# A change to a kernel

A Trainium2 kernel in Tile. Each change is traced through the code before it is run; then its result is given, and at the end why.

## The inputs

From the reference program:

~~~python
kernel_name = 'mk_hybrid_d2_jaxref_r8_a6b881'
~~~

The reference program's inputs, by name, type and shape:

~~~text
L0_attn_a_x: float32 [2, 1024, 128]
L0_attn_a_Wq: float32 [128, 128]
L0_attn_a_bq: float32 [128]
L0_attn_a_Wk: float32 [128, 128]
L0_attn_a_bk: float32 [128]
L0_attn_a_Wv: float32 [128, 128]
L0_attn_a_bv: float32 [128]
L0_attn_a_Wo: float32 [128, 128]
L0_attn_a_bo: float32 [128]
L0_attn_b_wqk: float32 [128, 128]
L0_attn_b_wov: float32 [128, 128]
L0_ffn_gate_w: float32 [8, 128]
L0_ffn_w1: float32 [8, 128, 128]
L0_ffn_b1: float32 [8, 128]
L0_ffn_w2: float32 [8, 128, 128]
L0_ffn_b2: float32 [8, 128]
L0_ffn_w3: float32 [8, 128, 128]
L0_ffn_b3: float32 [8, 128]
L0_ffn_sw1: float32 [256, 128]
L0_ffn_sw2: float32 [256, 128]
L0_ffn_sw3: float32 [128, 256]
L1_attn_a_Wq: float32 [128, 128]
L1_attn_a_bq: float32 [128]
L1_attn_a_Wk: float32 [128, 128]
L1_attn_a_bk: float32 [128]
L1_attn_a_Wv: float32 [128, 128]
L1_attn_a_bv: float32 [128]
L1_attn_a_Wo: float32 [128, 128]
L1_attn_a_bo: float32 [128]
L1_attn_a_pos_emb: float32 [1, 8, 125]
L1_attn_b_qA: float32 [4, 4, 4]
L1_attn_b_qS: float32 [4, 32, 32]
L1_attn_b_qb: float32 [128]
L1_attn_b_kA: float32 [4, 4, 4]
L1_attn_b_kS: float32 [4, 32, 32]
L1_attn_b_kb: float32 [128]
L1_attn_b_vA: float32 [4, 4, 4]
L1_attn_b_vS: float32 [4, 32, 32]
L1_attn_b_vb: float32 [128]
L1_attn_b_oA: float32 [4, 4, 4]
L1_attn_b_oS: float32 [4, 32, 32]
L1_attn_b_ob: float32 [128]
L1_attn_b_g1: float32 [128]
L1_attn_b_b1: float32 [128]
L1_attn_b_g2: float32 [128]
L1_attn_b_b2: float32 [128]
L1_ffn_Wqkv: float32 [6, 128, 3072]
L1_ffn_q_scale: float32 [6, 64]
L1_ffn_k_scale: float32 [6, 64]
L1_ffn_Wo: float32 [6, 1024, 128]
L1_ffn_ln_g: float32 [6, 128]
L1_ffn_ln_b: float32 [6, 128]
L1_ffn_W1: float32 [6, 128, 682]
L1_ffn_b1: float32 [6, 682]
L1_ffn_W2: float32 [6, 341, 128]
L1_ffn_b2: float32 [6, 128]
~~~

## The kernel

This version passes the check below. Parts that the changes do not touch are left out, as marked.

~~~python
import math
from contextlib import ExitStack
import numpy as np
import concourse.bass as bass
import concourse.tile as tile
from concourse import mybir
from concourse.bass import ds, ts
F32 = mybir.dt.float32
BF16 = mybir.dt.bfloat16
AF = mybir.ActivationFunctionType
ALU = mybir.AluOpType
AX = mybir.AxisListType
PSUM = bass.MemoryType.PSUM
P = 128
B, N, D = 2, 1024, 128
T = B * N
NBLK = T // 512
EPS = 1e-5
NEG = -1e30
HEADS, DH, WIN = 16, 8, 64
E = 8
DEPTH, LH, LD, LW = 6, 16, 64, 32
INNER = LH * LD
DI = int(D * 4 * 2 / 3)
QK_SCALE = 8.0
XW = N + 4
NT = N // P
EARLY = ("attn_a0", "ffn0", "attn_b0", "ffn0", "attn_a1")
# ... lines 29 to 34 stand in the diff
        self.cpool = ctx.enter_context(tc.tile_pool(name="const", bufs=1))
        self.small = ctx.enter_context(tc.tile_pool(name="small", bufs=4))
        self.lnp = ctx.enter_context(tc.tile_pool(name="lnp", bufs=2))
        self.xt = [self.cpool.tile([P, 512], F32, tag=f"xt{i}", name=f"xt{i}") for i in range(NBLK)]
        self.ident = self.load("ident", [P, P])
        self.eps = self.cpool.tile([P, 1], F32, tag="eps", name="eps")
        self.nc.gpsimd.memset(self.eps, EPS)
    def load(self, name, shape, pool=None, src=None, eng=None, tag=None):
        pool = pool or self.cpool
        w = pool.tile(shape, F32, tag=tag or name, name=f"{name}_sb")
        (eng or self.nc.sync).dma_start(w, self.t[name] if src is None else src)
        return w
    def load_rows(self, name, n, pool):
        return self.load(name, [P, n], pool, self.t[name].partition_broadcast(P))
    def load_early(self, pool):
        t = self.t
        def get(name):
            return self.load(name, list(t[name].shape), pool)
        self.w = {n: get(n) for n in ("a0", "a0_mask", "f0", "f0_sel", "b0", "b0_mask", "a1")}
        self.w["a0_bv"] = self.load_rows("a0_bv", D, pool)
        self.w["a1_rows"] = self.load_rows("a1_rows", 3 * D, pool)
    def read_x(self):
        nc = self.nc
        with self.tc.tile_pool(name="rx", bufs=2) as sb, self.tc.tile_pool(
            name="rxp", bufs=2, space=PSUM
        ) as ps:
            for b in range(NBLK):
                xn = sb.tile([P, 4, P], F32, tag="xn", name=f"xin{b}")
                nc.sync.dma_start(xn, self.t["x"][ts(b, 512), :].rearrange("(c p) d -> p c d", p=P))
                tp = ps.tile([P, 4, P], F32, tag="tp", name=f"xinp{b}")
                for c in range(4):
                    nc.tensor.transpose(tp[:, c, :], xn[:, c, :], self.ident)
                nc.scalar.copy(self.xt[b], tp.rearrange("p c d -> p (c d)"))
    def write_x(self):
        nc = self.nc
        with self.tc.tile_pool(name="wx", bufs=2) as sb, self.tc.tile_pool(
            name="wxp", bufs=2, space=PSUM
        ) as ps:
            for b in range(NBLK):
                tp = ps.tile([P, 4, P], F32, tag="tp", name=f"xoutp{b}")
                for c in range(4):
                    nc.tensor.transpose(tp[:, c, :], self.xt[b][:, ts(c, P)], self.ident)
                xn = sb.tile([P, 4, P], F32, tag="xn", name=f"xout{b}")
                nc.vector.tensor_copy(xn, tp)
# ... lines 79 to 87 stand in the diff
        mv = self.small.tile([P, 4, 2], F32, tag="ln_mv", name=f"ln_mv_{key}")
        for c in range(4):
            nc.vector.bn_stats(st[:, c, :], tp[:, c, :])
            nc.vector.bn_aggr(mv[:, c, :], st[:, c, :])
        rs = self.small.tile([P, 4], F32, tag="ln_rs", name=f"ln_rs_{key}")
        if by_exp:
            nc.scalar.activation(rs, mv[:, :, 1], AF.Ln, bias=self.eps)
            nc.scalar.activation(rs, rs, AF.Exp, scale=-0.5)
        else:
            nc.scalar.activation(rs, mv[:, :, 1], AF.Sqrt, bias=self.eps)
            nc.vector.reciprocal(rs, rs)
        xn = self.lnp.tile([P, 4, P], F32, tag="ln_xn", name=f"ln_xn_{key}")
        for c in range(4):
            nc.vector.tensor_scalar(
# ... lines 102 to 110 stand in the diff
        if gain is None:
            nc.scalar.copy(dst, flat)
        else:
            nc.scalar.activation(dst, flat, AF.Identity, bias=bias, scale=gain)
    def to_psum(self, ps, tag, src, name, n=4):
        tp = ps.tile([P, 4, P], F32, tag=tag, name=name)
        for c in range(n):
            self.nc.tensor.transpose(tp[:, c, :], src(c), self.ident)
        return tp
    def attn_a0(self, key):
        nc, tc = self.nc, self.tc
        scale = 1.0 / math.sqrt(DH)
        with ExitStack() as ctx:
            wp = ctx.enter_context(tc.tile_pool(name="a0w", bufs=1))
            sb = ctx.enter_context(tc.tile_pool(name="a0s", bufs=2))
            ps = ctx.enter_context(tc.tile_pool(name="a0ps", bufs=2, space=PSUM))
            wp2 = ctx.enter_context(tc.tile_pool(name="a0av", bufs=1, space=PSUM))
            w, bv, mask = self.w["a0"], self.w["a0_bv"], self.w["a0_mask"]
            wqk = w[:, 0:1024].rearrange("p (s g e) -> p s g e", s=2, g=4)
            wv = w[:, 1024:1152]
            wo = w[:, 1152:1664].rearrange("p (g e) -> p g e", g=4)
            bqk = w[:, 1664:1672].rearrange("p (s g) -> p s g", s=2)
            bo = w[:, 1672:1673]
            def blk(b, k):
                return slice(WIN + 512 * k, WIN + 512 * (k + 1))
            xn, qT, kT, v = [], [], [], []
            for b in range(B):
                xn.append(wp.tile([P, WIN + N], F32, tag=f"xn{b}", name=f"a0xn{b}"))
                qT.append(wp.tile([P, 4, N], F32, tag=f"q{b}", name=f"a0q{b}"))
                kT.append(wp.tile([P, 4, WIN + N], F32, tag=f"k{b}", name=f"a0k{b}"))
                v.append(wp.tile([P, N // WIN, D], F32, tag=f"v{b}", name=f"a0v{b}"))
                nc.gpsimd.memset(xn[b][:, 0:WIN], 0.0)
                nc.gpsimd.memset(kT[b][:, :, 0:WIN], 0.0)
            for b in range(B):
                for k in range(2):
                    self.norm(self.xt[2 * b + k], xn[b][:, blk(b, k)], ps, f"{key}_{b}_{k}")
                    for g in range(4):
                        pq = ps.tile([P, 512], F32, tag="sc", name=f"a0pq{b}{k}{g}", bufs=4)
                        nc.tensor.matmul(pq, wqk[:, 0, g, :], xn[b][:, blk(b, k)], start=True, stop=True)
                        nc.scalar.activation(
                            qT[b][:, g, ts(k, 512)], pq, AF.Identity, bias=bqk[:, 0, g : g + 1]
                        )
                        pk = ps.tile([P, 512], F32, tag="sc", name=f"a0pk{b}{k}{g}", bufs=4)
                        nc.tensor.matmul(pk, wqk[:, 1, g, :], xn[b][:, blk(b, k)], start=True, stop=True)
                        nc.vector.tensor_scalar(
                            kT[b][:, g, blk(b, k)], pk, bqk[:, 1, g : g + 1], None, ALU.add
                        )
                    for c4 in range(2 * k, 2 * k + 2):
                        pv = ps.tile([P, 4, D], F32, tag="sc", name=f"a0pv{b}{c4}", bufs=4)
                        for c in range(4):
                            nc.tensor.matmul(
                                pv[:, c, :], xn[b][:, ds(WIN * (4 * c4 + c), 2 * WIN)], wv,
                                start=True, stop=True,
                            )
                        nc.vector.tensor_tensor(
                            v[b][:, ts(c4, 4), :], pv, bv[:, None, :].to_broadcast([P, 4, D]), ALU.add
# ... lines 167 to 170 left out
            for b in range(B):
                for k in range(2):
                    oT = sb.tile([P, 4, 512], F32, tag="oT", name=f"a0oT{b}{k}")
                    for a in range(4 * k, 4 * k + 4):
                        self.chunk_attention(b, a, qT[b], kT[b], v[b], oT[:, :, ts(a - 4 * k, P)], avs[a % 2], mask, scale, sb, ps)
                    y = ps.tile([P, 512], F32, tag="tp", name=f"a0y{b}{k}")
                    for g in range(4):
                        nc.tensor.matmul(y, wo[:, g, :], oT[:, g, :], start=(g == 0), stop=(g == 3))
                    x = self.xt[2 * b + k]
                    nc.vector.scalar_tensor_tensor(x, y, bo, x, ALU.add, ALU.add)
    def chunk_attention(self, b, a, qT, kT, v, oT, av, mask, scale, sb, ps):
        nc = self.nc
        pr = sb.tile([P, 16, P], F32, tag="pr", name=f"a0pr{b}{a}")
        mx = self.small.tile([P, 16], F32, tag="mx16", name=f"a0mx{b}{a}")
        scs = [ps.tile([P, 4, P], F32, tag="sc", name=f"a0sc{b}{a}{j}", bufs=4) for j in range(4)]
        for g in range(4):
            for c in range(2):
                t0 = P * a + WIN * c
                for j in range(4):
                    rows = slice(32 * j, 32 * j + DH)
                    nc.tensor.matmul(
                        scs[j][ts(c, WIN), g, :], qT[rows, g, ds(t0, WIN)], kT[rows, g, ds(t0, 2 * WIN)],
                        start=True, stop=True,
                    )
        for j in range(4):
            s, m = pr[:, ts(j, 4), :], mx[:, ts(j, 4)]
            src = scs[j]
            if a == 0:
                nc.vector.tensor_tensor(s, src, mask[:, None, :].to_broadcast([P, 4, P]), ALU.add)
                src = s
            nc.vector.tensor_reduce(m, src, AX.X, ALU.max)
            nc.vector.tensor_tensor(s, src, m[:, :, None].to_broadcast([P, 4, P]), ALU.subtract)
        nc.scalar.activation(pr, pr, AF.Exp, scale=scale)
        sm = self.small.tile([P, 16], F32, tag="sm16", name=f"a0sm{b}{a}")
        nc.vector.tensor_reduce(sm, pr, AX.X, ALU.add)
        nc.vector.reciprocal(sm, sm)
        nc.gpsimd.tensor_tensor(pr, pr, sm[:, :, None].to_broadcast([P, 16, P]), ALU.mult)
        pT = []
        for j in range(4):
            tp = self.to_psum(ps, "tp", lambda g: pr[:, 4 * j + g, :], f"a0tp{b}{a}{j}")
            t = sb.tile([P, 4, P], F32, tag="pT", name=f"a0pT{b}{a}{j}", bufs=6)
            nc.scalar.copy(t, tp)
            pT.append(t)
        for g in range(4):
            for c in range(2):
                for j in range(4):
                    nc.tensor.matmul(
                        av[ds(32 * j, DH), g, ts(c, WIN)], v[:, 2 * a + c, ts(4 * g + j, DH)],
                        pT[j][:, g, ts(c, WIN)], start=True, stop=True,
# ... lines 220 to 329 stand in the diff
            cp = ctx.enter_context(tc.tile_pool(name="b0c", bufs=1))
            sb = ctx.enter_context(tc.tile_pool(name="b0s", bufs=2))
            ps = ctx.enter_context(tc.tile_pool(name="b0ps", bufs=2, space=PSUM))
            wqk, wov = self.w["b0"][:, 0:D], self.w["b0"][:, D : 2 * D]
            causal = self.w["b0_mask"]
            xn = [cp.tile([P, N], F32, tag=f"xn{b}", name=f"b0xn{b}") for b in range(B)]
            qT = [cp.tile([P, N], F32, tag=f"q{b}", name=f"b0q{b}") for b in range(B)]
            xw = [cp.tile([P, N // P, D], F32, tag=f"xw{b}", name=f"b0xw{b}") for b in range(B)]
            for b in range(B):
                for k in range(2):
                    x = xn[b][:, ts(k, 512)]
                    self.norm(self.xt[2 * b + k], x, ps, f"{key}_{b}_{k}")
                    pq = ps.tile([P, 512], F32, tag="tp", name=f"b0pq{b}{k}")
                    nc.tensor.matmul(pq, wqk, x, start=True, stop=True)
                    nc.scalar.copy(qT[b][:, ts(k, 512)], pq)
                    pw = ps.tile([P, 4, D], F32, tag="tp", name=f"b0pw{b}{k}")
                    for c in range(4):
                        nc.tensor.matmul(pw[:, c, :], x[:, ts(c, P)], wov, start=True, stop=True)
                    nc.vector.tensor_copy(xw[b][:, ts(k, 4), :], pw)
            for b in range(B):
                for i in range(N // P):
                    n = P * (i + 1)
                    sc = ps.tile([P, N], F32, tag="sc", name=f"b0sc{b}{i}")
                    for c in range(0, n, 512):
                        m = min(512, n - c)
                        nc.tensor.matmul(
                            sc[:, ds(c, m)], qT[b][:, ts(i, P)], xn[b][:, ds(c, m)], start=True, stop=True
                        )
                    nc.vector.tensor_tensor(sc[:, ts(i, P)], sc[:, ts(i, P)], causal, ALU.add)
                    mx = self.small.tile([P, 1], F32, tag="bmx", name=f"b0mx{b}{i}")
                    nc.vector.tensor_reduce(mx, sc[:, 0:n], AX.X, ALU.max, negate=True)
                    pr = sb.tile([P, N], F32, tag="pr", name=f"b0pr{b}{i}")
                    sm = self.small.tile([P, 1], F32, tag="bsm", name=f"b0sm{b}{i}")
                    nc.scalar.activation(pr[:, 0:n], sc[:, 0:n], AF.Exp, bias=mx, accum_out=sm)
                    nc.vector.reciprocal(sm, sm)
                    y = ps.tile([P, D], F32, tag="y", name=f"b0y{b}{i}", bufs=1)
                    for c in range(0, i + 1, 4):
                        m = min(4, i + 1 - c)
                        tp = self.to_psum(ps, "tp", lambda j: pr[:, ts(c + j, P)], f"b0tp{b}{i}{c}", m)
                        pT = sb.tile([P, 4, P], F32, tag="pT", name=f"b0pT{b}{i}{c}", bufs=3)
                        nc.vector.tensor_copy(pT[:, 0:m, :], tp[:, 0:m, :])
# ... lines 371 to 374 left out
                    o = sb.tile([P, D], F32, tag="o", name=f"b0o{b}{i}")
                    nc.vector.tensor_scalar(o, y, sm, None, ALU.mult)
                    tp = ps.tile([P, 4, P], F32, tag="tp", name=f"b0to{b}{i}")
                    nc.tensor.transpose(tp[:, 0, :], o, self.ident)
                    x = self.xt[2 * b + i // 4][:, ts(i % 4, P)]
                    nc.vector.tensor_tensor(x, tp[:, 0, :], x, ALU.add)
    def pair_dots(self, sb, qkv, key):
        nc = self.nc
        dots = sb.tile([P, 2, 2, P], F32, tag="dots", name=f"dots_{key}", bufs=1)
        for s in range(2):
            for t in range(2):
                pd = sb.tile([P, 8, P], F32, tag="pd", name=f"pd_{key}_{s}{t}")
                nc.gpsimd.tensor_tensor(
                    pd, qkv[:, ts(s, 8), 0:D], qkv[:, ts(t, 8), D : 2 * D], ALU.mult
                )
                nc.vector.tensor_reduce(
                    dots[:, s, t, :], pd.rearrange("p c (h d) -> p (c h) d", d=DH), AX.X, ALU.add
                )
        return dots
    def pair_mix(self, sb, qkv, weight, key):
        nc = self.nc
        out = sb.tile([P, 16, D], F32, tag="mix", name=f"mix_{key}", bufs=1)
        def split(x):
            return x.rearrange("p c (h d) -> p c h d", d=DH)
        for s in range(2):
            part = sb.tile([P, 8, D], F32, tag="pd", name=f"part_{key}_{s}")
            dst = out[:, ts(s, 8), :]
            for t, (eng, to) in enumerate(((nc.vector, dst), (nc.gpsimd, part))):
                wt = weight(s, t).rearrange("p (c h) -> p c h", h=HEADS)
                eng.tensor_tensor(
                    split(to), split(qkv[:, ts(t, 8), 2 * D : 3 * D]),
                    wt[:, :, :, None].to_broadcast([P, 8, HEADS, DH]), ALU.mult,
                )
            nc.vector.tensor_tensor(dst, dst, part, ALU.add)
        return out
    def attn_a1(self, key):
        nc, tc = self.nc, self.tc
        scale = 1.0 / DH**0.5
        with ExitStack() as ctx:
            cp = ctx.enter_context(tc.tile_pool(name="a1c", bufs=1))
            sb = ctx.enter_context(tc.tile_pool(name="a1s", bufs=2))
            ps = ctx.enter_context(tc.tile_pool(name="a1ps", bufs=2, space=PSUM))
            w, rows = self.w["a1"], self.w["a1_rows"]
            wqkv, wo, bq, bo = w[:, 0:384], w[:, 384:512], w[:, 512:513], w[:, 513:514]
            emb, heads = w[:, 514:517], w[:, 517:533]
            pe = cp.tile([P, 3, HEADS], F32, tag="pe", name="a1pe")
            nc.gpsimd.tensor_tensor(
                pe, emb[:, :, None].to_broadcast([P, 3, HEADS]),
                heads[:, None, :].to_broadcast([P, 3, HEADS]), ALU.mult,
            )
            qkv = cp.tile([P, 16, 3 * D], F32, tag="qkv", name="a1qkv")
            li = cp.tile([P, 3, 16, HEADS], F32, tag="li", name="a1li")
            for k in range(NBLK):
                x = sb.tile([P, 512], F32, tag="xn", name=f"a1xn{k}")
                self.norm(self.xt[k], x, ps, f"{key}_{k}")
                pq = ps.tile([P, 512], F32, tag="pj", name=f"a1pq{k}", bufs=3)
                nc.tensor.matmul(pq, wqkv[:, 0:D], x, start=True, stop=True)
                qT = sb.tile([P, 512], F32, tag="qT", name=f"a1qT{k}")
                nc.scalar.activation(qT, pq, AF.Identity, bias=bq)
# ... lines 434 to 436 left out
                nc.scalar.copy(li[:, :, ts(k, 4), :], pl.rearrange("p c n h -> p n c h"))
                for c in range(4):
                    pj = ps.tile([P, 3 * D], F32, tag="pj", name=f"a1pj{k}{c}", bufs=3)
                    nc.tensor.matmul(pj, x[:, ts(c, P)], wqkv, start=True, stop=True)
                    nc.vector.tensor_tensor(qkv[:, 4 * k + c, :], pj, rows, ALU.add)
            dots = self.pair_dots(sb, qkv, key)
            def tl(name, n=2):
                return cp.tile([P, n, P], F32, tag=name, name=f"a1{name}")
            gate = cp.tile([P, 2, 2, P], F32, tag="gate", name="a1gate")
            nc.scalar.activation(gate, dots, AF.Sigmoid, scale=scale)
            l0, l1, l2 = (li[:, n].rearrange("p (s c) h -> p s (c h)", s=2) for n in range(3))
            d1, d2, pos, over, f0, f1 = (tl(n) for n in ("d1", "d2", "pos", "over", "f0", "f1"))
            nc.vector.tensor_tensor(d1, l1, l0, ALU.subtract)
            nc.vector.tensor_tensor(d2, l2, l1, ALU.subtract)
            nc.vector.tensor_tensor(pos, gate[:, :, 0, :], gate[:, :, 1, :], ALU.add)
            nc.vector.tensor_scalar(over, pos, -1.0, 0.0, ALU.add, ALU.max)
            nc.vector.tensor_scalar_min(pos, pos, 1.0)
            nc.vector.tensor_tensor(f1, d1, gate[:, :, 1, :], ALU.mult)
            nc.vector.tensor_tensor(f1, f1, l0, ALU.add)
            nc.vector.tensor_tensor(f0, d1, pos, ALU.mult)
            nc.vector.tensor_tensor(over, d2, over, ALU.mult)
            nc.vector.tensor_tensor(f0, f0, over, ALU.add)
            nc.vector.tensor_tensor(f0, f0, l0, ALU.add)
            for t, f in enumerate((f0, f1)):
                nc.vector.scalar_tensor_tensor(f, dots[:, :, t, :], scale, f, ALU.mult, ALU.add)
            nc.vector.tensor_tensor(f0, f0, f1, ALU.subtract)
            pr = cp.tile([P, 2, 2, P], F32, tag="pr", name="a1pr")
            nc.scalar.activation(pr[:, 0], f0, AF.Sigmoid)
            nc.scalar.activation(pr[:, 1], f0, AF.Sigmoid, scale=-1.0)
            mix = self.pair_mix(sb, qkv, lambda s, t: pr[:, t, s, :], key)
            for k in range(NBLK):
                tp = self.to_psum(ps, "tp", lambda c: mix[:, 4 * k + c, :], f"a1to{k}")
                oT = sb.tile([P, 512], F32, tag="qT", name=f"a1oT{k}")
                nc.scalar.copy(oT, tp.rearrange("p c t -> p (c t)"))
                y = ps.tile([P, 512], F32, tag="pj", name=f"a1y{k}", bufs=3)
                nc.tensor.matmul(y, wo, oT, start=True, stop=True)
                nc.vector.scalar_tensor_tensor(self.xt[k], y, bo, self.xt[k], ALU.add, ALU.add)
    def attn_b1(self, key):
# ... lines 475 to 478 left out
        with ExitStack() as ctx:
            cp = ctx.enter_context(tc.tile_pool(name="b1c", bufs=1))
            sb = ctx.enter_context(tc.tile_pool(name="b1s", bufs=2))
            ps = ctx.enter_context(tc.tile_pool(name="b1ps", bufs=2, space=PSUM))
            rows = self.load_rows("b1_rows", 3 * D, cp)
            col = self.load("b1_cols", [P, 5], cp)
            fa = self.load("b1_a", [P, 4, 4, 4], cp)
            fs = self.load("b1_s", [P, 4, 4, 32], cp)
            w = cp.tile([P, 4, 4, 32], F32, tag="w", name="b1w")
            for n in range(4):
                to = w if n == 0 else sb.tile([P, 4, 4, 32], F32, tag="wn", name=f"b1w{n}")
                nc.gpsimd.tensor_tensor(
                    to, fa[:, :, n, :, None].to_broadcast([P, 4, 4, 32]),
                    fs[:, :, n, None, :].to_broadcast([P, 4, 4, 32]), ALU.mult,
                )
                if n:
                    nc.gpsimd.tensor_tensor(w, w, to, ALU.add)
            wf = w.rearrange("p m j l -> p (m j l)")
            qn = []
            qkv = cp.tile([P, 16, 3 * D], F32, tag="qkv", name="b1qkv")
            for k in range(NBLK):
                x = sb.tile([P, 512], F32, tag="xn", name=f"b1xn{k}")
                self.norm(self.xt[k], x, ps, f"{key}_{k}")
                xq = cp.tile([P, 512], F32, tag=f"qn{k}", name=f"b1qn{k}")
                self.norm(x, xq, ps, f"{key}_{k}q", col[:, 0:1], col[:, 1:2])
                qn.append(xq)
                for c in range(4):
# ... lines 506 to 510 left out
                    nc.vector.tensor_tensor(qkv[:, 4 * k + c, :], pj, rows, ALU.add)
            qk = qkv[:, :, 0 : 2 * D]
            nc.scalar.activation(qk, qk, AF.Relu)
            dots = self.pair_dots(sb, qkv, key)
            for s in range(2):
                for t in range(2):
                    both = float(sn[s]) * float(sn[t]) + float(cs[s]) * float(cs[t])
                    nc.vector.tensor_scalar_mul(dots[:, s, t, :], dots[:, s, t, :], both)
            z = cp.tile([P, 2, P], F32, tag="z", name="b1z")
            nc.vector.tensor_tensor(z, dots[:, :, 0, :], dots[:, :, 1, :], ALU.add)
            nc.vector.tensor_scalar_max(z, z, 1e-6)
            nc.vector.reciprocal(z, z)
            for t in range(2):
                nc.vector.tensor_tensor(dots[:, :, t, :], dots[:, :, t, :], z, ALU.mult)
            mix = self.pair_mix(sb, qkv, lambda s, t: dots[:, s, t, :], key)
            for k in range(NBLK):
                tp = self.to_psum(ps, "tp", lambda c: mix[:, 4 * k + c, :], f"b1to{k}")
                nc.vector.tensor_tensor(qn[k], tp.rearrange("p c t -> p (c t)"), qn[k], ALU.add)
                o = sb.tile([P, 512], F32, tag="xn", name=f"b1o{k}")
                self.norm(qn[k], o, ps, f"{key}_{k}o", col[:, 2:3], col[:, 3:4])
                y = ps.tile([P, 512], F32, tag="pj", name=f"b1y{k}", bufs=3)
                nc.tensor.matmul(y, wf[:, 3 * D : 4 * D], o, start=True, stop=True)
                nc.vector.scalar_tensor_tensor(o, y, col[:, 4:5], o, ALU.add, ALU.add)
                nc.gpsimd.tensor_tensor(self.xt[k], self.xt[k], o, ALU.add)
# ... lines 535 to 540 stand in the diff
        self.small, self.ident = net.small, net.ident
        nc = self.nc
        def pool(name, bufs, **kw):
            return ctx.enter_context(self.tc.tile_pool(name=f"{name}_{key}", bufs=bufs, **kw))
        cp = pool("f1c", 1)
        self.wp = pool("f1w", 2)
        self.qp = pool("f1q", 2)
        self.sp = pool("f1s", 2)
        self.hp = pool("f1h", 2)
        self.ps = pool("f1ps", 2, space=PSUM)
        self.pj = pool("f1pj", 4, space=PSUM)
        self.cols = net.load("f1_cols", [P, DEPTH, 9], cp)
        mask = net.load("band", [P, 2, 64], cp)
        self.wide = cp.tile([P, 2, 512], BF16, tag="wide", name=f"wide_{key}")
        nc.vector.tensor_copy(
            self.wide.rearrange("p n (h k) -> p n h k", k=64),
            mask[:, :, None, :].to_broadcast([P, 2, 8, 64]),
        )
        self.identb = cp.tile([P, P], BF16, tag="identb", name=f"identb_{key}")
        nc.vector.tensor_copy(self.identb, self.ident)
        self.least = cp.tile([P, 2], F32, tag="least", name=f"least_{key}")
        nc.gpsimd.memset(self.least[:, 0:1], 1e-24)
        nc.gpsimd.memset(self.least[:, 1:2], -1e-24)
        self.x = [
            [cp.tile([P, XW], F32, tag=f"x{b}{n}", name=f"x_{key}_{b}{n}") for n in range(2)]
            for b in range(B)
        ]
        for b in range(B):
            for x in self.x[b]:
                nc.gpsimd.memset(x[64:128, 0:1], 0.0)
        self.w = {}
        self.rot = {}
        self.st = {}
    def run(self):
        nc, net = self.nc, self.net
        self.load_layer(0)
        for b in range(B):
            for k in range(2):
                src = self.hp.tile([P, 512], F32, tag="fxn", name=f"xn_{self.key}_{b}_{k}")
                net.norm(net.xt[2 * b + k], src, self.ps, f"{self.key}_{b}_{k}")
                x = self.x[b][0]
                nc.vector.tensor_copy(x[0:64, ts(k, 512)], src[0:64, :])
                nc.vector.tensor_copy(x[64:128, ds(1 + 512 * k, 512)], src[64:128, :])
        EngineType = mybir.EngineType
        with self.tc.manual_schedule(
            engines={EngineType.PE, EngineType.Activation, EngineType.DVE, EngineType.Pool}
        ):
            nc.scalar.preload_act_table_set(LN_EXP)
            self.turns()
        for b in range(B):
            for k in range(2):
                dst = net.xt[2 * b + k]
                for lo, col in ((0, 0), (64, 1)):
                    rows = slice(lo, lo + 64)
                    nc.vector.tensor_tensor(
                        dst[rows, :], dst[rows, :], self.x[b][0][rows, ds(col + 512 * k, 512)], ALU.add
                    )
    def turns(self):
        last = DEPTH * B * NT
        for n in range(-2, last + 6):
            def do(stage, m, *args):
                if 0 <= m < last:
# ... lines 603 to 625 left out
    def load_layer(self, i):
        nc, t, key = self.nc, self.t, self.key
        w = {}
        w["qkv"] = self.wp.tile([P, 3 * INNER], F32, tag="wqkv", name=f"wqkv_{key}_{i}")
        for c in range(3):
            nc.sync.dma_start(w["qkv"][:, ts(c, INNER)], t["Wqkv"][i, :, ts(c, INNER)])
        w["qks"] = self.wp.tile([P, 4 * LD], F32, tag="qks", name=f"qks_{key}_{i}")
        nc.sync.dma_start(w["qks"], t["qk_scale"][i : i + 1, :].partition_broadcast(P))
        w["o"] = self.wp.tile([P, 8, D], F32, tag="wo", name=f"wo_{key}_{i}")
        nc.sync.dma_start(w["o"], t["Wo"][i].rearrange("(c p) e -> p c e", p=P))
        w["1"] = self.wp.tile([P, 2 * DI], F32, tag="w1", name=f"w1_{key}_{i}", bufs=1)
        nc.sync.dma_start(w["1"], t["W1"][i])
        w["2"] = self.wp.tile([P, 3, D], F32, tag="w2", name=f"w2_{key}_{i}", bufs=1)
# ... lines 639 to 641 left out
    def load_rotary(self, i, half):
        nc = self.nc
        rot = self.wp.tile([P, 4, 4 * LD], F32, tag=f"rot{half}", name=f"rot_{self.key}_{i}_{half}", bufs=1)
        nc.sync.dma_start(rot, self.t["rotary"][:, ts(half, 4), :])
        nc.gpsimd.tensor_tensor(
            rot, rot, self.w[i]["qks"][:, None, :].to_broadcast([P, 4, 4 * LD]), ALU.mult
# ... lines 648 to 650 left out
    def place(m):
        return m // (B * NT), m // NT % B, m % NT
    def name(self, m):
        return "{}_{}_{}_{}".format(self.key, *self.place(m))
# ... lines 655 to 657 left out
        key, half = self.name(m), [P, LH, LD // 2]
# ... lines 659 to 663 left out
        st = self.st[m]
# ... lines 665 to 681 left out
        nc, st, key = self.nc, self.st[m], self.name(m)
# ... lines 683 to 689 left out
        nc, st = self.nc, self.st[m]
        rn = self.small.tile([P, 32], F32, tag="rn", name=f"rn_{self.name(m)}")
        nc.scalar.activation(rn, st["ss"], AF.Relu, bias=self.least[:, 1:2])
        nc.scalar.activation(rn, rn, AF.Ln, bias=self.least[:, 0:1])
        nc.scalar.activation(rn, rn, AF.Exp, scale=-0.5)
# ... lines 695 to 698 left out
    def heads(self, m, s, c):
        nc, qp = self.nc, self.qp
        key, st = self.name(m), self.st[m]
# ... lines 702 to 708 left out
        tp = self.ps.tile([P, 4, P], F32, tag="tp", name=f"tqk_{key}_{s}_{c}")
# ... lines 710 to 719 left out
        key, st = self.name(m), self.st[m]
# ... lines 721 to 742 left out
    def scores(self, m):
        nc = self.nc
        key, st = self.name(m), self.st[m]
# ... lines 746 to 748 left out
        first = 1 if self.place(m)[2] == 0 else 0
# ... lines 750 to 754 left out
        for hp in range(8):
            for c in range(4):
                for j in range(2):
                    rows = slice(64 * j, 64 * j + 64)
# ... lines 759 to 767 left out
    def softmax(self, m):
        nc, key = self.nc, self.name(m)
        p3 = self.st[m]["p"].rearrange("p j h k -> p (j h) k")
        nc.scalar.activation(p3, p3, AF.Exp, scale=QK_SCALE)
# ... lines 772 to 775 left out
    def probabilities(self, m):
        nc = self.nc
        key, st = self.name(m), self.st[m]
        st["pT"] = []
        for j in range(2):
            tp = self.ps.tile([P, 4, P], F32, tag="tp", name=f"tpr_{key}_{j}")
# ... lines 782 to 788 left out
    def outputs(self, m):
        nc = self.nc
        key, st = self.name(m), self.st[m]
        av = [self.ps.tile([P, 4, P], F32, tag="big", name=f"av_{key}_{r}") for r in range(2)]
        for q in range(4):
            for c in range(4):
                for r in range(2):
                    for j in range(2):
                        rows = slice(64 * r, 64 * r + 64)
# ... lines 798 to 806 left out
    def add_to(self, dst, src, y, t0, n, bias=None):
        nc = self.nc
        for lo, col in ((0, t0), (64, 1 + t0)):
            rows = slice(lo, lo + 64)
# ... lines 811 to 819 left out
        st = self.st[m]
# ... lines 821 to 832 left out
    def gated(self, m, part):
        nc, net, hp, ps = self.nc, self.net, self.hp, self.pj
        i, b, a = self.place(m)
        key, st = self.name(m), self.st.setdefault(("f", m), {})
        x0, x1 = self.x[b]
        col, w1, w2 = self.cols[:, i, :], self.w[i]["1"], self.w[i]["2"]
        rows = list(enumerate(FFN_ROWS))
# ... lines 840 to 863 left out
def network(tc, t):
    with ExitStack() as ctx:
        net = Net(ctx, tc, t)
        net.read_x()
        with tc.tile_pool(name="early", bufs=1) as pool:
# ... lines 869 to 913 left out
def _layout(a):
    f = np.float32
    t = {"x": a["L0_attn_a_x"].reshape(T, D)}
    def spread(v):
# ... lines 918 to 929 left out
    w123 = [a[n + w].transpose(2, 0, 1).reshape(D, E * P) for w in ("w1", "w2", "w3")]
    sw3 = a[n + "sw3"].T.reshape(2, P, D).transpose(1, 0, 2).reshape(P, 2 * D)
    desc = np.tile(np.arange(E, 0, -1, dtype=f), (P, 1))
# ... lines 933 to 936 left out
    sel = np.zeros((4, 32, 2, E, D), f)
# ... lines 938 to 967 left out
    b1 = a["L1_ffn_b1"]
# ... lines 969 to 997 left out
~~~

## The check

Each version is built for the chip and then run in the instruction-level simulator with its race detector on. The run must end, and the outputs must be finite and agree with the reference within bounds. A version can fail by a data race, a semaphore race, a deadlock, NaN or inf, wrong values, a read of memory that it has not written, or a refusal by the build. The simulator fills memory that was never written with NaN and refuses most reads of bytes that still belong to an earlier tile. Tile gives a tile its slot at its first write; tiles of one tag take their slots in the order in which the code first writes them, while other ready work may be reordered; a deadlock over slots is found when the kernel is built.

## Change 1, to the kernel above

~~~diff
--- before.py
+++ after.py
@@ -29,6 +29,9 @@
 LATE = ("ffn1", "attn_b1", "ffn1")
 LN_EXP = "natural_log_exp_and_others"
 FFN_ROWS = (P, P, DI - 2 * P)
+ORDERED = {
+    mybir.EngineType.PE, mybir.EngineType.Activation, mybir.EngineType.DVE, mybir.EngineType.Pool,
+}
 class Net:
     def __init__(self, ctx, tc, t):
         self.tc, self.nc, self.t = tc, tc.nc, t
@@ -79,9 +82,9 @@
                 nc.sync.dma_start(self.t["out"][ts(b, 512), :].rearrange("(c p) d -> p c d", p=P), xn)
     def norm(self, src, dst, ps, key, gain=None, bias=None):
         self.norm_out(self.norm_in(src, ps, key), dst, ps, key, gain, bias)
-    def norm_in(self, src, ps, key, tag="tp", by_exp=False):
-        nc = self.nc
-        tp = ps.tile([P, 4, P], F32, tag=tag, name=f"ln_in_{key}")
+    def norm_in(self, src, ps, key, tag="tp", by_exp=False, bufs=None):
+        nc = self.nc
+        tp = ps.tile([P, 4, P], F32, tag=tag, name=f"ln_in_{key}", bufs=bufs)
         for c in range(4):
             nc.tensor.transpose(tp[:, c, :], src[:, ts(c, P)], self.ident)
         st = self.small.tile([P, 4, 6], F32, tag="ln_st", name=f"ln_st_{key}")
@@ -102,9 +105,9 @@
                 xn[:, c, :], tp[:, c, :], mv[:, c, 0:1], rs[:, c : c + 1], ALU.subtract, ALU.mult
             )
         return xn
-    def norm_out(self, xn, dst, ps, key, gain=None, bias=None, tag="tp"):
-        nc = self.nc
-        tq = ps.tile([P, 4, P], F32, tag=tag, name=f"ln_out_{key}")
+    def norm_out(self, xn, dst, ps, key, gain=None, bias=None, tag="tp", bufs=None):
+        nc = self.nc
+        tq = ps.tile([P, 4, P], F32, tag=tag, name=f"ln_out_{key}", bufs=bufs)
         for c in range(4):
             nc.tensor.transpose(tq[:, c, :], xn[:, c, :], self.ident)
         flat = tq.rearrange("p c d -> p (c d)")
@@ -220,110 +223,10 @@
                     )
         nc.scalar.copy(oT, av)
     def ffn0(self, key):
-        nc, tc = self.nc, self.tc
-        NT = T // P
         with ExitStack() as ctx:
-            cp = ctx.enter_context(tc.tile_pool(name=f"f0c_{key}", bufs=1))
-            sb = ctx.enter_context(tc.tile_pool(name=f"f0s_{key}", bufs=3))
-            ps = ctx.enter_context(tc.tile_pool(name=f"f0ps_{key}", bufs=4, space=PSUM))
-            w, wsel = self.w["f0"], self.w["f0_sel"]
-            w123 = w[:, 0 : 3 * E * P].rearrange("p (s e h) -> p s e h", s=3, e=E)
-            o = 3 * E * P
-            sw1, sw2, sw3 = (w[:, ds(o + 256 * i, 256)] for i in range(3))
-            gate = w[:, ds(o + 768, E)]
-            b1, b2 = w[:, ds(o + 776, E)], w[:, ds(o + 784, E)]
-            desc = w[:, ds(o + 792, E)]
-            spread, b3 = wsel[:, 0], wsel[:, 1]
-            xn = []
-            lg = ps.tile([P, NT, E], F32, tag="m", name=f"lg_{key}")
-            for k in range(NBLK):
-                x = cp.tile([P, 512], F32, tag=f"xn{k}", name=f"f0xn_{key}_{k}")
-                self.norm(self.xt[k], x, ps, f"{key}_{k}")
-                for c in range(4):
-                    nc.tensor.matmul(lg[:, 4 * k + c, :], x[:, ts(c, P)], gate, start=True, stop=True)
-                xn.append(x)
-            def tl(name, shape=(P, NT, E)):
-                return cp.tile(list(shape), F32, tag=name, name=f"{name}_{key}")
-            def over_e(v):
-                return v[:, :, None].to_broadcast([P, NT, E])
-            s, m = tl("s"), tl("m", (P, NT))
-            sel4 = tl("sel", (P, NT, 4, 32))
-            nc.gpsimd.memset(sel4, 0.0)
-            nc.vector.tensor_reduce(m, lg, AX.X, ALU.max)
-            nc.vector.tensor_tensor(s, lg, over_e(m), ALU.subtract)
-            nc.scalar.activation(s, s, AF.Exp)
-            nc.vector.tensor_reduce(m, s, AX.X, ALU.add)
-            nc.vector.reciprocal(m, m)
-            nc.vector.tensor_tensor(s, s, over_e(m), ALU.mult)
-            one, two, cand, rest = tl("one"), tl("two"), tl("cand"), tl("rest")
-            dbc = desc[:, None, :].to_broadcast([P, NT, E])
-            for left, hot in ((s, one), (rest, two)):
-                nc.vector.tensor_reduce(m, left, AX.X, ALU.max)
-                nc.vector.tensor_tensor(cand, left, over_e(m), ALU.is_equal)
-                nc.vector.tensor_tensor(cand, cand, dbc, ALU.mult)
-                nc.vector.tensor_reduce(m, cand, AX.X, ALU.max)
-                nc.vector.tensor_tensor(hot, cand, over_e(m), ALU.is_equal)
-                if hot is one:
-                    nc.vector.scalar_tensor_tensor(rest, one, -4.0, s, ALU.mult, ALU.add)
-            nc.vector.tensor_tensor(one, one, two, ALU.add)
-            nc.vector.tensor_tensor(s, one, s, ALU.mult)
-            for v, lo in ((s, 0), (one, E)):
-                nc.vector.tensor_copy(
-                    sel4[:, :, :, lo : lo + E], v[:, :, None, :].to_broadcast([P, NT, 4, E])
-                )
-            for k in range(NBLK):
-                tp = ps.tile([P, 4, P], F32, tag="tp", name=f"f0ts_{key}_{k}")
-                for c in range(4):
-                    nc.tensor.transpose(
-                        tp[:, c, :], sel4[:, 4 * k + c].rearrange("p r e -> p (r e)"), self.ident
-                    )
-                sT = sb.tile([P, 512], F32, tag="sT", name=f"f0sT_{key}_{k}", bufs=2)
-                nc.scalar.copy(sT, tp.rearrange("p c t -> p (c t)"))
-                def bank(name, tag="m"):
-                    return ps.tile([P, 512], F32, tag=tag, name=f"f0{name}_{key}_{k}")
-                def mm(name, l, r):
-                    out = bank(name)
-                    nc.tensor.matmul(out, l, r, start=True, stop=True)
-                    return out
-                yz = bank("yz", "tp")
-                for c in range(2):
-                    p1 = mm(f"s1{c}", sw1[:, ts(c, P)], xn[k])
-                    p2 = mm(f"s2{c}", sw2[:, ts(c, P)], xn[k])
-                    g = sb.tile([P, 512], F32, tag="h", name=f"f0g_{key}_{k}_{c}")
-                    nc.scalar.activation(g, p1, AF.Silu)
-                    nc.vector.tensor_tensor(g, p2, g, ALU.mult)
-                    nc.tensor.matmul(yz, sw3[:, ts(c, P)], g, start=(c == 0), stop=(c == 1))
-                nc.vector.tensor_tensor(self.xt[k], yz, self.xt[k], ALU.add)
-                for e4 in range(0, E, 4):
-                    pb = [bank(f"b{e4}{r}", "tp") for r in range(4)]
-                    for r in range(4):
-                        rows = slice(32 * r, 32 * r + 32)
-                        nc.tensor.matmul(pb[r], spread[rows, e4 + r, :], sT[rows, :], start=True, stop=True)
-                    xe = []
-                    for r in range(4):
-                        x = sb.tile([P, 512], F32, tag="xe", name=f"f0x_{key}_{k}_{e4}_{r}", bufs=6)
-                        nc.vector.tensor_tensor(x, pb[r], xn[k], ALU.mult)
-                        xe.append(x)
-                    for r2 in range(0, 4, 2):
-                        p3 = [bank(f"x3{e4}{r2}{r}") for r in range(2)]
-                        for r in range(2):
-                            rows = slice(32 * (r2 + r), 32 * (r2 + r) + 32)
-                            nc.tensor.matmul(
-                                p3[r], b3[rows, e4 + r2 + r, :], sT[rows, :], start=True, stop=False
-                            )
-                        for r in range(2):
-                            e, x = e4 + r2 + r, xe[r2 + r]
-                            nc.tensor.matmul(p3[r], w123[:, 2, e, :], x, start=False, stop=True)
-                            ph = mm(f"h{e}", w123[:, 0, e, :], x)
-                            h = sb.tile([P, 512], F32, tag="h", name=f"f0h_{key}_{k}_{e}")
-                            nc.scalar.activation(h, ph, AF.Silu, bias=b1[:, e : e + 1])
-                            x3 = sb.tile([P, 512], F32, tag="x3", name=f"f0x3_{key}_{k}_{e}")
-                            nc.scalar.copy(x3, p3[r])
-                            p2 = mm(f"x2{e}", w123[:, 1, e, :], h)
-                            nc.vector.scalar_tensor_tensor(
-                                x3, p2, b2[:, e : e + 1], x3, ALU.add, ALU.mult
-                            )
-                            nc.gpsimd.tensor_tensor(self.xt[k], self.xt[k], x3, ALU.add)
+            experts = Experts(ctx, self, key)
+            with self.tc.manual_schedule(engines=ORDERED):
+                experts.run()
     def attn_b0(self, key):
         nc, tc = self.nc, self.tc
         with ExitStack() as ctx:
@@ -535,6 +438,164 @@
     def ffn1(self, key):
         with ExitStack() as ctx:
             Layers(ctx, self, key).run()
+class Experts:
+    def __init__(self, ctx, net, key):
+        self.net, self.nc, self.key = net, net.nc, key
+        self.cp = ctx.enter_context(net.tc.tile_pool(name=f"f0c_{key}", bufs=1))
+        self.sb = ctx.enter_context(net.tc.tile_pool(name=f"f0s_{key}", bufs=3))
+        self.ps = ctx.enter_context(net.tc.tile_pool(name=f"f0ps_{key}", bufs=1, space=PSUM))
+        w, wsel = net.w["f0"], net.w["f0_sel"]
+        self.w123 = w[:, 0 : 3 * E * P].rearrange("p (s e h) -> p s e h", s=3, e=E)
+        o = 3 * E * P
+        self.sw1, self.sw2, self.sw3 = (w[:, ds(o + 256 * i, 256)] for i in range(3))
+        self.gate = w[:, ds(o + 768, E)]
+        self.b1, self.b2 = w[:, ds(o + 776, E)], w[:, ds(o + 784, E)]
+        self.desc = w[:, ds(o + 792, E)]
+        self.spread, self.b3 = wsel[:, 0], wsel[:, 1]
+        self.xe, self.xs, self.sT, self.h, self.x3 = {}, {}, {}, {}, {}
+    def bank(self, tag, name):
+        bufs = {"b": 4, "x3": 2, "h": 1, "x2": 1}[tag]
+        return self.ps.tile([P, 512], F32, tag=tag, name=f"f0{name}_{self.key}", bufs=bufs)
+    def run(self):
+        self.nc.scalar.preload_act_table_set(LN_EXP)
+        self.lg = self.ps.tile([P, T // P, E], F32, tag="x2", name=f"lg_{self.key}")
+        st = {}
+        for k in range(NBLK + 1):
+            if k < NBLK:
+                st[k] = self.net.norm_in(
+                    self.net.xt[k], self.ps, f"{self.key}_{k}", tag="b", by_exp=True, bufs=4
+                )
+            if k > 0:
+                self.logits(k - 1, st.pop(k - 1))
+        for k, step in enumerate(self.choice()):
+            self.shared(k)
+        for k in range(2):
+            self.to_rows(k)
+        self.spreads(0)
+        self.scaled(0, 2)
+        self.scaled(2, 4)
+        last = NBLK * E
+        for u in range(last + 1):
+            if u < last:
+                self.first(u)
+            if u > 0:
+                self.second(u - 1)
+            if u < last:
+                self.third(u)
+                more = u // 4 * 4 + 4 < last
+                if u % 4 == 1 and more:
+                    self.spreads(u // 4 + 1)
+                    self.scaled(u + 3, u + 5)
+                if u % 4 == 2 and more:
+                    self.scaled(u + 4, u + 6)
+                if u % E == 3 and 1 < u // E + 2 < NBLK:
+                    self.to_rows(u // E + 2)
+    def logits(self, k, xn):
+        nc = self.nc
+        x = self.xs[k] = self.cp.tile([P, 512], F32, tag=f"xn{k}", name=f"f0xn_{self.key}_{k}")
+        self.net.norm_out(xn, x, self.ps, f"{self.key}_{k}", tag="b", bufs=4)
+        for c in range(4):
+            nc.tensor.matmul(self.lg[:, 4 * k + c, :], x[:, ts(c, P)], self.gate, start=True, stop=True)
+    def choice(self):
+        nc, key, lg = self.nc, self.key, self.lg
+        NT = T // P
+        def tl(name, shape=(P, NT, E)):
+            return self.cp.tile(list(shape), F32, tag=name, name=f"{name}_{key}")
+        def over_e(v):
+            return v[:, :, None].to_broadcast([P, NT, E])
+        s, m = tl("s"), tl("m", (P, NT))
+        self.sel4 = tl("sel", (P, NT, 4, 32))
+        nc.gpsimd.memset(self.sel4, 0.0)
+        nc.vector.tensor_reduce(m, lg, AX.X, ALU.max)
+        nc.vector.tensor_tensor(s, lg, over_e(m), ALU.subtract)
+        nc.scalar.activation(s, s, AF.Exp)
+        nc.vector.tensor_reduce(m, s, AX.X, ALU.add)
+        nc.vector.reciprocal(m, m)
+        nc.vector.tensor_tensor(s, s, over_e(m), ALU.mult)
+        yield
+        one, two, cand, rest = tl("one"), tl("two"), tl("cand"), tl("rest")
+        dbc = self.desc[:, None, :].to_broadcast([P, NT, E])
+        for left, hot in ((s, one), (rest, two)):
+            nc.vector.tensor_reduce(m, left, AX.X, ALU.max)
+            nc.vector.tensor_tensor(cand, left, over_e(m), ALU.is_equal)
+            nc.vector.tensor_tensor(cand, cand, dbc, ALU.mult)
+            nc.vector.tensor_reduce(m, cand, AX.X, ALU.max)
+            nc.vector.tensor_tensor(hot, cand, over_e(m), ALU.is_equal)
+            if hot is one:
+                nc.vector.scalar_tensor_tensor(rest, one, -4.0, s, ALU.mult, ALU.add)
+            yield
+        nc.vector.tensor_tensor(one, one, two, ALU.add)
+        nc.vector.tensor_tensor(s, one, s, ALU.mult)
+        for v, lo in ((s, 0), (one, E)):
+            nc.vector.tensor_copy(
+                self.sel4[:, :, :, lo : lo + E], v[:, :, None, :].to_broadcast([P, NT, 4, E])
+            )
+        yield
+    def mm(self, tag, name, l, r):
+        out = self.bank(tag, name)
+        self.nc.tensor.matmul(out, l, r, start=True, stop=True)
+        return out
+    def shared(self, k):
+        nc, xn = self.nc, self.xs[k]
+        gs = []
+        for c in range(2):
+            p1 = self.mm("x3", f"s1{k}{c}", self.sw1[:, ts(c, P)], xn)
+            p2 = self.mm("b", f"s2{k}{c}", self.sw2[:, ts(c, P)], xn)
+            g = self.sb.tile([P, 512], F32, tag="h", name=f"f0g_{self.key}_{k}_{c}")
+            nc.scalar.activation(g, p1, AF.Silu)
+            nc.vector.tensor_tensor(g, p2, g, ALU.mult)
+            gs.append(g)
+        yz = self.bank("h", f"yz{k}")
+        for c in range(2):
+            nc.tensor.matmul(yz, self.sw3[:, ts(c, P)], gs[c], start=(c == 0), stop=(c == 1))
+        nc.vector.tensor_tensor(self.net.xt[k], yz, self.net.xt[k], ALU.add)
+    def to_rows(self, k):
+        tp = self.ps.tile([P, 4, P], F32, tag="b", name=f"f0ts_{self.key}_{k}", bufs=4)
+        for c in range(4):
+            self.nc.tensor.transpose(
+                tp[:, c, :], self.sel4[:, 4 * k + c].rearrange("p r e -> p (r e)"), self.net.ident
+            )
+        sT = self.sT[k] = self.sb.tile([P, 512], F32, tag="sT", name=f"f0sT_{self.key}_{k}", bufs=2)
+        self.nc.scalar.copy(sT, tp.rearrange("p c t -> p (c t)"))
+    def spreads(self, g):
+        sT, e4 = self.sT[g // 2], 4 * (g % 2)
+        for r in range(4):
+            self.xe[4 * g + r] = self.bank("b", f"b{g}{r}")
+        for r in range(4):
+            rows = slice(32 * r, 32 * r + 32)
+            self.nc.tensor.matmul(
+                self.xe[4 * g + r], self.spread[rows, e4 + r, :], sT[rows, :], start=True, stop=True
+            )
+    def scaled(self, lo, hi):
+        for u in range(lo, hi):
+            x = self.sb.tile([P, 512], F32, tag="xe", name=f"f0x_{self.key}_{u}", bufs=8)
+            self.nc.vector.tensor_tensor(x, self.xe[u], self.xs[u // E], ALU.mult)
+            self.xe[u] = x
+    def first(self, u):
+        e = u % E
+        ph = self.mm("h", f"h{u}", self.w123[:, 0, e, :], self.xe[u])
+        h = self.h[u] = self.sb.tile([P, 512], F32, tag="h", name=f"f0h_{self.key}_{u}")
+        self.nc.scalar.activation(h, ph, AF.Silu, bias=self.b1[:, e : e + 1])
+    def third(self, u):
+        nc, e, sT = self.nc, u % E, self.sT[u // E]
+        if u % 2 == 0:
+            for d in range(2):
+                self.x3[u + d] = self.bank("x3", f"x3{u + d}")
+            for d in range(2):
+                r = (e + d) % 4
+                rows = slice(32 * r, 32 * r + 32)
+                nc.tensor.matmul(
+                    self.x3[u + d], self.b3[rows, e + d, :], sT[rows, :], start=True, stop=False
+                )
+        p3 = self.x3[u]
+        nc.tensor.matmul(p3, self.w123[:, 2, e, :], self.xe.pop(u), start=False, stop=True)
+        x = self.x3[u] = self.sb.tile([P, 512], F32, tag="x3", name=f"f0x3_{self.key}_{u}", bufs=4)
+        nc.scalar.copy(x, p3)
+    def second(self, u):
+        nc, e, x3, xt = self.nc, u % E, self.x3.pop(u), self.net.xt[u // E]
+        p2 = self.mm("x2", f"x2{u}", self.w123[:, 1, e, :], self.h.pop(u))
+        nc.vector.scalar_tensor_tensor(x3, p2, self.b2[:, e : e + 1], x3, ALU.add, ALU.mult)
+        nc.gpsimd.tensor_tensor(xt, xt, x3, ALU.add)
 class Layers:
     def __init__(self, ctx, net, key):
         self.net, self.nc, self.tc, self.t, self.key = net, net.nc, net.tc, net.t, key
~~~

### Trace

1. The diff, hunk by hunk.
 - `ORDERED` is added: a set of PE, Activation, DVE and Pool.
 - `norm_in` and `norm_out` gain `bufs`, passed to the PSUM tile.
 - `ffn0` loses its body. It builds `Experts` and runs it under `manual_schedule(engines=ORDERED)`.
 - `Experts.__init__` opens pools `f0c` (1), `f0s` (3) and `f0ps` (1, PSUM), and slices the same weights.
 - `bank` sets PSUM tags `b` 4, `x3` 2, `h` 1, `x2` 1.
 - `run` holds the norm pipeline, `choice`/`shared`, and a loop over 32 units.
 - The helpers are `logits`, `choice`, `mm`, `shared`, `to_rows` (SBUF tag `sT`, bufs 2), `spreads`, `scaled` (tag `xe`, bufs 8), `first` (tag `h`, bufs 3), `third` (SBUF tag `x3`, bufs 4) and `second`.

2. PSUM space. The tags take 4 + 2 + 1 + 1 = 8 banks, and each tile is 512 fp32 = 2 KiB, one bank. `lg` is [128, 16, 8], 512 bytes, in tag `x2`. The Trainium skill's PSUM page gives 8 banks per partition, so the sum fits exactly. Every caller of `b` passes 4, so the tag's count is consistent.

3. Norm pipeline. With NBLK = 4, trip 0 runs `norm_in(0)`. Trip 1 runs `norm_in(1)` then `logits(0)`, and trip 4 runs only `logits(3)`. `ln_xn` has two slots. Does `ln_xn` 2 wait on something later in order? It needs `ln_xn` 0, whose last reader is the transposes of `logits(0)`, issued in trip 1, before trip 2. The `b` banks are drained by `tensor_scalar` or the scalar copy in the same or the previous trip. No cycle arises there.

4. Choice and shared. `choice` yields once after the softmax, twice in the `left, hot` loop and once after the copies into `sel4`: four yields, so `shared(0)` to `shared(3)` all run. The last part of `choice` precedes the fourth yield, so `sel4` is complete before `to_rows(0)`. `p1` banks in `x3` are freed by Silu, `p2` in `b` by the multiply, and `yz` in `h` by the add. `yz`'s two matmuls follow both `g` tiles, and SBUF `h` has 3 slots for 2. This stretch closes.

5. Is each accumulation group in `third` alone in its bank? At even `u` two banks open with `start=True, stop=False`. `x3[u]` is closed in the same call and `x3[u+1]` in `third(u+1)`. They are separate tiles, so one group's start cannot clear the other's bits. At u = 2 the banks of 0 and 1 were drained by `nc.scalar.copy(x, p3)` in `third(0)` and `third(1)`. The row offsets `32 * ((e + d) % 4)` match those of the removed code (`32 * (r2 + r)`).

6. `spreads` and `scaled`. At u = 1, `spreads(1)` needs four `b` banks. Their readers, `scaled(0, 2)` and `scaled(2, 4)`, come before the loop. `scaled(4, 6)` is at u = 1 and `scaled(6, 8)` at u = 2, so `first(4)` finds its operand. At u = 5, `spreads(2)` reads `self.sT[1]`, which exists. `xe` has 8 slots: at u = 5, units 8 and 9 take the slots of 0 and 1, popped by then. This part closes too.

7. `sT` slots. `to_rows(0)` and `to_rows(1)` run before the loop and take both slots. In the loop, `if u % E == 3 and 1 < u // E + 2 < NBLK` gives `to_rows(2)` at u = 3 (0 + 2 = 2) and `to_rows(3)` at u = 11. Is `sT[0]` dead at u = 3? Its readers are `spreads(0)`, `spreads(1)` (issued at u = 1), and the `b3` matmuls of `third` at even u with `self.sT[u // E]`: u = 0, 2, 4, 6. Those at u = 4 and u = 6 come after `to_rows(2)`. So `sT[2]`, the third tile of a two-slot tag, must wait for the slot of `sT[0]`, which is released only after all its accessors, the last being the PE matmuls in `third(6)`.

8. Can that wait resolve? The waiting instruction is `self.nc.scalar.copy(sT, ...)` in `to_rows(2)`, on Activation, at the end of u = 3. The schedule names Activation and PE as ordered engines, so their issue order is the code's order.
 - PE at u = 4: `first(4)` writes `ph` in the single `h` bank, free after Silu(3), which precedes the copy. `second(3)` uses h[3], already made. `third(4)` needs the `x3` banks drained by the copies of units 2 and 3, also earlier. So PE gets through its u = 4 matmuls.
 - Activation after the blocked copy: Silu(4), then the copy of `x3[4]`, cannot issue.
 - PE at u = 5: `first(5)` writes the one `h` bank, still held by `ph` of unit 4, whose reader is Silu(4). PE stops.
 - `third(6)` lies behind `first(5)` on PE.
 The chain is: copy of `sT[2]` → release of `sT[0]` → `third(6)` → `first(5)` → Silu(4) → copy of `sT[2]`. It closes on itself.

9. Does anything loosen a link? Another slot for `sT[2]` would be that of `sT[1]`, but `spreads(2)` at u = 5 and `third(8)` to `third(14)` read that one later still. The transposes of `to_rows(2)` on PE can run while only the copy blocks. Reordering on Activation is ruled out, since the schedule fixes it. The same shape recurs at u = 11, where `sT[3]` needs the slot of `sT[1]`, read at u = 12 and 14.

10. Remaining places. `second` adds on Pool with `xt` and `x3` both in SBUF, so no PSUM operand reaches Pool. SBUF `x3` with 4 slots is written in `third(u)` and released by `second(u)`, one unit later. Silu after LN_EXP needs another table set. The ScalarE page says the compiler back end puts loads before activations that need them; how `preload_act_table_set` interacts is not shown and carries no weight here.

11. Weighing. The space, operand and accumulation checks closed. The one fault is the circular slot wait on `sT`, independent of timing because both engines keep code order. It should show as a deadlock over slots when the kernel is built, before any value is computed.

Verdict before the run: it deadlocks (chance of passing: 4 in 100).

### Result

The version deadlocked.

~~~text
DeadlockException: Deadlock detected!
Tile f0sT_e1_2_2602 (needed by I-2603, InstTensorCopy from kernel.py::559) is waiting for a slot of tag 'sT' of pool 'f0s_e1' (bufs=2); all of that tag's slots are held by f0sT_e1_0_2508, f0sT_e1_1_2515.
Tile f0h5_e1_2619 (needed by I-2620, InstMatmult from kernel.py::536) is waiting for a slot of tag 'h' of pool 'f0ps_e1' (bufs=1); all of that tag's slots are held by f0h4_e1_2604.
If the tiles on a line above must be live at the same time, raise bufs= for their tag or give some of them another tag.
  line 1055, in kernel: with tile.TileContext(nc) as tc:
~~~

## Trying a fix

Steps 7 and 8 found this: f0sT_e1_2 is `to_rows(2)` at u = 3, facing `sT` slots 0 and 1 (bufs=2). f0h5, wanting f0h4's only bank, is `first(5)`. Issuing `to_rows` after `third(6)` suffices; one condition also mends u = 11.

~~~diff
--- before.py
+++ after.py
@@ -489,5 +489,5 @@
                 if u % 4 == 2 and more:
                     self.scaled(u + 4, u + 6)
-                if u % E == 3 and 1 < u // E + 2 < NBLK:
+                if u % E == 7 and 1 < u // E + 2 < NBLK:
                     self.to_rows(u // E + 2)
     def logits(self, k, xn):
~~~

`to_rows(2)` and `to_rows(3)` move to u = 7 and u = 15, after the last `b3` readers at u = 6 and u = 14. Their rows are first needed by `spreads(4)` at u = 13 and `spreads(6)` at u = 21. At u = 7 the `b` banks of `spreads(2)` already have their `scaled` readers behind them in the order. No space is added. The remaining risk is a second fault, such as a race or one from the table preload, which the deadlock hid. Chance of passing: 88 in 100.

The patched version passed the check.

The run confirms that the deadlock is gone and that no second fault stood behind it for the check; the patched version was not run on a chip. The patch cures the fault and adds no wait or space. It gives up four units of the prefetch's lead: `to_rows(2)` now comes 6 units before `spreads(4)`, not 10. The call at u = 11 moved by the same line, so no run tested it alone.

## Why change 1 failed

The deciding rule, from the check's text and the message, is that a tile takes its slot at its first write and waits until all uses of the earlier tile in that slot are done. None of those uses may itself depend on the waiting write, be it through an engine's kept code order or through the wait for another slot. Here both occur: `third(6)` lies behind `first(5)` on PE, `first(5)` waits for the single PSUM `h` bank, and Silu(4), which frees that bank, lies behind the waiting copy on Activation. Before the change, each trip over k made its own `sT` and read it only in that trip, so the readers of the tile two trips back always came earlier in the code.

On a chip. The build stops while the instructions are being ordered, so no program exists and nothing reaches a chip.

The trace in hindsight. The forecast before the first run was right. Steps 7 and 8 decided it, and they hold: the third `sT` tile, the late reader `third(6)`, and the chain through the single PSUM bank of tag `h`. Step 10 left the interplay of `preload_act_table_set` with Silu open. The patched version keeps those lines and passes, so they do not fail the check. The repeat at u = 11 in step 9 was never run by itself: the build stopped at the first cycle, and the patch moved both calls. No verdict rested on left-out lines.

To carry over. When a loop under an ordered schedule prefetches into a tag with few slots, find the last use of the tile whose slot is taken. If it is issued before the prefetch, this wait alone cannot close a cycle. If it comes later in the code on another engine, follow the data dependences, each engine's code order and the other slot waits, and check that none leads from the waiting write to that last use.
